# A change to a kernel

A Trainium2 kernel in raw Bass. Each change is traced through the code before it is run; then its result is given, and at the end why.

## The inputs

From the reference program:

~~~python
kernel_name = 'mk_metaformer_d2_conv_nchw256_r4_e4d76e'
~~~

The reference program's inputs, by name, type and shape:

~~~text
x: float32 [8, 64, 24, 24]
L0_conv_w11: float32 [32, 64]
L0_conv_g1: float32 [32]
L0_conv_b1: float32 [32]
L0_conv_m1: float32 [32]
L0_conv_v1: float32 [32]
L0_conv_w12: float32 [64, 496]
L0_conv_g2: float32 [64]
L0_conv_b2: float32 [64]
L0_conv_m2: float32 [64]
L0_conv_v2: float32 [64]
L0_conv_wfc: float32 [64, 128]
L0_conv_bfc: float32 [64]
L0_ffn_Wr: float32 [64, 8]
L0_ffn_br: float32 [8]
L0_ffn_W1: float32 [8, 64, 128]
L0_ffn_b1: float32 [8, 128]
L0_ffn_W2: float32 [8, 128, 64]
L0_ffn_b2: float32 [8, 64]
L0_ffn_gamma: float32 [64]
L0_ffn_beta: float32 [64]
L1_conv_w: float32 [64, 64, 3, 3]
L1_ffn_Wg: float32 [64, 8]
L1_ffn_bg: float32 [8]
L1_ffn_W1: float32 [8, 64, 256]
L1_ffn_b1: float32 [8, 256]
L1_ffn_W2: float32 [8, 256, 64]
L1_ffn_b2: float32 [8, 64]
~~~

## The kernel

This version passes the check below. Parts that the changes do not touch are left out, as marked.

~~~python
from contextlib import ExitStack
import numpy as np
import concourse.bass as bass
from concourse import mybir
BATCH, CH, HT, WD = 8, 64, 24, 24
PIX = HT * WD
MID = 32
EXP = 8
F0 = 128
F1 = 256
HID = F1 // 128
PAIRS = BATCH // 2
COLS = PAIRS * PIX
BANK = 384
TILE = 128
NT = COLS // TILE
NCH = COLS // BANK
CT = BANK // TILE
GROUPS = 2
GCH = NCH // GROUPS
GCOLS = COLS // GROUPS
GTILES = NT // GROUPS
GN = 2 * GTILES
PIECES = 4
PIECE = BANK // PIECES
STATS = 3
STAT = BANK // STATS
HALFPIX = PIX // 2
ROWS = HT // 2
GT = 4
TAPS = 9
PADW = WD + 2
PADN = (HT + 2) * PADW
CAPACITY = -(-BATCH * PIX * 5 // (4 * EXP))
UNITS = EXP * HID
TEAM = 2
TEAMS = EXP // TEAM
BLOCKS = F1 // 64
# ... lines 39 to 41 left out
ALU = mybir.AluOpType
ACT = mybir.ActivationFunctionType
AX = mybir.AxisListType.X
EARLY = {
# ... lines 46 to 53 left out
LATE = {
# ... lines 55 to 57 left out
def places(table):
    out, at = {}, 0
    for name, n in table.items():
        out[name] = (at, at + n)
        at += n
    return out, at
def chunk(c):
    return slice(c * BANK, (c + 1) * BANK)
def tiles(c):
    return range(CT * c, CT * (c + 1))
def chunks_for(p):
    return -(-(p + 1) * PIX // BANK)
def chunks_under(q):
    return -(-(SPANS[q][0] + SPANS[q][1]) // BANK)
def images_for(c):
    return -(-(c + 1) * BANK // PIX)
def images_in(c):
    return c * BANK // PIX
def pieces(c):
    out, a = [], c * BANK
    while a < (c + 1) * BANK:
        p, y0 = a // PIX, a % PIX // WD
        ny = min(HT - y0, ((c + 1) * BANK - a) // WD)
        out.append((p, y0, ny))
        a += ny * WD
    return out
RT_SUM, RT_L1, RT_SOFT1, RT_PICKED, RT_L2, RT_IDX, RT_DIFF, RT_WD, RT_WB, RT_WDT, RT_B2 = 1, 3, 5, 11, 12, 13, 15, 21, 22, 23, 24
GT_LOGITS, GT_APART, GT_ALL = 1, 9, 18
GATE_PIECES = 4
FAR = 3e38
SPANS = [(0, 512), (512, 512), (1024, 512), (1536, 512), (2048, 256)]
STEPS = len(SPANS) * TEAMS * BLOCKS
RING = 2
HELD = 4
BOTH_FROM = 7
GATE_LOADS = [[(0, 2), (2, 4), (4, 8)]] + [[(0, 8)]] * (len(SPANS) - 1)
LN_BANK = [[6, 7, 5, 0, 1, 6], [7, 6, 7, 6, 7, 5]]
BATCHES = [[[0], [1, 2], [3, 4, 5]], [[0, 1, 2], [3, 4], [5]]] + [[[0, 1, 2], [3, 4, 5]]] * 3
ROWS_AT = [0, 3, 6, 6, 6]
SUMS_BANK = [[6, 7, 0], [7, 6, 5]]
AMP_BANK = [2, 3]
Y_BANK = [4, 0]
FC_BANK = [5, 1]
SLOTS = 8
TURNED_BANK = [5, 7]
GROUP_BANK = [0, 6]
CONV_PAIR = [1, 2, 3, 3]
LOGIT_BANK = [5, 6]
TURN_BANK = [6, 7]
def batch_of(i, c):
    return next(b for b, cs in enumerate(BATCHES[i]) if c in cs)
ROOTED = [(0, 0), (0, 1), (0, 2), (1, 0), (1, 1), (1, 2), (2, 1), (3, 0), (3, 1), (4, 0)]
def rooted_by(i, b):
    return len([k for k in range(b + 1) if (i, k) in ROOTED])
def sums_bank(i, b):
    return SUMS_BANK[i][b] if i < 2 else ln_bank(i, BATCHES[i][b][1])
def same_bank(i, c):
    return max([k for k in range(c) if ln_bank(i, k) == ln_bank(i, c)], default=None)
def ln_bank(i, c):
    if (i, c) == (3, 2):
        return GROUP_BANK[1]
    return LN_BANK[i][c] if i < 2 else GROUP_BANK[c // GCH] + (c % GCH + i) % 2
def second_mixture():
    at = [(q, g, b) for q in range(len(SPANS)) for g in range(TEAMS) for b in range(BLOCKS)]
    out = [("hidden", *at[n]) for n in range(2)]
    for n in range(0, STEPS, 2):
        out += [("hidden", *at[k]) for k in range(n + 2, min(n + 4, STEPS))] + [("down", *at[k]) for k in (n, n + 1)]
    return out
ORDER = {
# ... lines 127 to 144 left out
        moments 1 1, moments 1 2, l1 4, l1 5, root 1 0, products 4 3, products 5 3, fc 4, fc 5, moments 1 3, moments 1 4, moments 1 5, root 1 1, root 1 2,
        router, select 0, hidden0 0, select_scaled 0, hidden0 1, hidden0 2, hidden0 3, select 1, hidden0 4, select_scaled 1, hidden0 5, hidden0 6, hidden0 7,
        hidden0 8, hidden0 9, moments 2 0, moments 2 1, moments 2 2, hidden0 10, hidden0 11, hidden0 12, hidden0 13, hidden0 14, hidden0 15, table 0,
        moments 3 0, square 3 1, square 3 2, copy 3 1, copy 3 2, moments 2 3, root 3 0, moments 2 4, moments 2 5, root 2 1, moments 4 0, square 3 3,
        moments 4 1, square 4 2, copy 4 2, copy 3 3, root 4 0, moments 3 4, moments 3 5, root 3 1, table 1, mix 3, gate 0 2, mix 7, moments 4 3, moments 4 4,
        moments 4 5, mix 10, gate 1 2, mix 60,
    """,
    "DVE": """
        root 0 0, constants, spread 0 0, root 0 1, spread 0 1, spread 0 2, l1 0, root 0 2, shifted 0, shifted 1, shifted 2, shifted 3, spread 0 3, spread 0 4,
        l1 1, shifted 4, shifted 5, spread 0 5, shifted 6, shifted 7, shifted 8, shifted 9, spread_l1 0, l1 2, shifted 10, shifted 11, shifted 12, shifted 13,
        shifted 14, shifted 15, shifted 16, shifted 17, shifted 18, shifted 19, shifted 20, l1 3, shifted 21, shifted 22, shifted 23, spread_l1 1, shifted 24,
        shifted 25, fc 0, fc 1, l1 4, shifted 26, shifted 27, shifted 28, shifted 29, shifted 30, shifted 31, shifted 32, spread_l1 2, spread_l1 3, shifted 33,
        shifted 34, shifted 35, shifted 36, shifted 37, fc 2, shifted 38, shifted 39, shifted 40, l1 5, shifted 41, shifted 42, shifted 43, shifted 44,
        shifted 45, shifted 46, shifted 47, root 1 0, fc 3, spread_l1 4, spread 1 0, spread_l1 5, spread 1 1, spread 1 2, fc 4, fc 5, center_w2, root 1 1, root 1 2,
        spread 1 3, spread 1 4, spread 1 5, router, down0 0 1, down0 1 1, root 2 0, spread 2 0, spread 2 1, spread 2 2, down0 2 1, down0 3 1, root 3 0, spread 3 0, spread 3 1, spread 3 2, root 2 1, conv 0, spread 2 3,
        spread 2 4, conv 1, spread 2 5, root 4 0, spread 4 0, spread 4 1, spread 4 2, root 3 1, gate 0 0, gate 0 1, gate 0 2, gate 0 3, turn_all 0,
        spread 3 3, spread 3 4, spread 3 5, conv 2, mix 1, conv 3, mix 1, root 4 1, mix 1, spread 4 3, spread 4 4, spread 4 5, mix 1, gate 1 0, gate 1 1,
        gate 1 2, gate 1 3, mix 1, turn_all 1, mix 15,
    """,
}
def order(engine):
    mix = iter([step for step in second_mixture()
                if engine == "PE" or (engine == "ACT" and step[0] == "hidden")
                or (engine == "DVE" and step[0] == "down" and step[3] == BLOCKS - 1)])
    out = []
    for entry in ORDER[engine].split(","):
        name, *at = entry.split() or [""]
        at = [int(a) for a in at]
        if name == "mix":
            out += [next(mix) for _ in range(at[0])]
        elif name:
            out.append((name, *at))
    return out
def build(nc, x, early_in, mix0_in, late_in, gates_hbm, out):
# ... lines 179 to 182 left out
    with ctx:
        def sb(name, shape, dt=F32):
            return ctx.enter_context(nc.sbuf_tensor(name, shape, dt))
        def sem(name):
            return ctx.enter_context(nc.semaphore(name))
# ... lines 188 to 190 left out
        def E(name, rows=128):
            return early[0:rows, at_e[name][0]:at_e[name][1]]
        def M(name, rows=128):
            return mix0[0:rows, at_m[name][0]:at_m[name][1]]
        def L(name, rows=128):
            return late[0:rows, at_l[name][0]:at_l[name][1]]
        X = sb("X", [128, COLS])
        D = sb("D", [128, COLS])
        Q = sb("Q", [128, COLS])
        N = sb("N", [128, COLS])
# ... lines 201 to 206 left out
        fill = sb("fill", [128, 128])
        eps = sb("eps", [128, 2])
        bnw = sb("bnw", [128, 8])
        unread = sb("unread", [128, 1])
        amp = sb("amp", [128, NCH, 2, BANK])
        amp_flat = amp[:, :, :, :].rearrange("p c h n -> p (c h n)")
        moved = sb("moved", [128, SLOTS, 2, BANK])
        rl1 = sb("rl1", [32 * PIECES, PIECE])
        rl1sq = sb("rl1sq", [32 * PIECES, 2, PIECE])
        h1 = sb("h1", [128, 4, PIX])
        gram = h1[:, :, 0:BANK]
        yraw = sb("yraw", [128, COLS])
        w1sel = sb("w1sel", [128, PAIRS, 2, F0])
        h0 = amp_flat[:, 0:COLS].rearrange("p (s n) -> p s n", s=4)
        tmp = [D[:, 0:512], D[:, 512:1024]]
        w2sum = sb("w2sum", [128, EXP + 1])
        imsum = sb("imsum", [128, 2, PAIRS])
        msum = sb("msum", [128, 2, BATCH])
        r8 = sb("r8", [8, 16, 8])
# ... lines 226 to 247 left out
        PS = ctx.enter_context(nc.psum_tensor("PS", [128, 8, 512], F32))
        def pair(k, n=BANK, lo=0, hi=128):
            return PS[lo:hi, 2 * k:2 * k + 2, 0:n]
        def psum(bank):
            return PS[:, bank, 0:BANK]
        def cols(t, c):
            return t[:, chunk(c)]
        def icols(t, p, lo=0, hi=128):
            return t[lo:hi, p * PIX:(p + 1) * PIX].rearrange("p (j n) -> p j n", j=2)
        def two(t):
            return t.rearrange("p (j n) -> p j n", j=2)
        x_in = [sem(f"x_in{i}") for i in range(PAIRS)]
        first_ld, rows_ld, early_ld, mix0_ld, late_ld = sem("first_ld"), sem("rows_ld"), sem("early_ld"), sem("mix0_ld"), sem("late_ld")
        filled, still, first_x = sem("filled"), sem("still"), sem("first_x")
# ... lines 262 to 264 left out
        root = sem("root")
        rows_zero, sel_zero, sel_done = sem("rows_zero"), sem("sel_zero"), sem("sel_done")
        LN = [{k: sem(f"ln{i}_{k}") for k in
               ("centered", "squared", "copied", "summed", "rooted", "inverted", "spread", "normed")}
              for i in range(5)]
        amp_mm, amp_done = sem("amp_mm"), sem("amp_done")
        moved_in = [sem(f"moved_in{i}") for i in range(SLOTS)]
        moved_sw = [sem(f"moved_sw{i}") for i in range(SLOTS)]
        l1_mm, l1_max, l1_inv, l1_sq, l1_bc = sem("l1_mm"), sem("l1_max"), sem("l1_inv"), sem("l1_sq"), sem("l1_bc")
        turned_mm, gram_done, y_mm, y_copied = sem("turned_mm"), sem("gram_done"), sem("y_mm"), sem("y_copied")
        y_scaled, y_act, fc_mm, x1_done = sem("y_scaled"), sem("y_act"), sem("fc_mm"), sem("x1_done")
        rt, rt_pe, rt_act = sem("rt"), sem("rt_pe"), sem("rt_act")
        w2_less = sem("w2_less")
        sel_w1, sel_w1p, sel_w2, sel_b1 = sem("sel_w1"), sem("sel_w1p"), sem("sel_w2"), sem("sel_b1")
        sel_w2p, sel_b1p = sem("sel_w2p"), sem("sel_b1p")
        f0_mm, f0_act, f0_out, f0_res = sem("f0_mm"), sem("f0_act"), sem("f0_out"), sem("f0_res")
        x2_done = sem("x2_done")
        img0 = sem("img0")
        conv_mm, x3_done = sem("conv_mm"), sem("x3_done")
# ... lines 284 to 290 left out
        def down_bank(m):
            return 6 if m >= BOTH_FROM and m % 2 else 4
        def ring(n):
            return (n + 1) % RING
        def hid(n, half):
            return h2[n // 2 % 2][:, 2 * (n % 2) + half, :]
        def hidden0_pair(n):
            return (0, 1, 3)[n % 3] if n < 8 else (1, 3)[n % 2]
        ov = out.rearrange("(h p) c y z -> h c p (y z)", h=2)
        xv = x.rearrange("(h p) c y z -> p h c (y z)", h=2)
        def landed_by(n):
            return 32 * ((n // GT + 1) // 2)
        def shift_group(queue, landed, c, t, parts):
            n = GT * c + t
            queue.wait_ge(amp_done, 2 * c + 2)
            if n >= SLOTS:
                queue.wait_ge(gram_done, 2 * (n - SLOTS) + 2)
            for s in parts:
                d = shift_of(t, s)
                rows = MID // 2 if d == MID // 2 else MID
                queue.dma_start(moved[MID * s:MID * s + rows, n % SLOTS, :, :], amp[64 * (s // 2) + d:64 * (s // 2) + d + rows, c, :, :]).then_inc(landed[n % SLOTS], 16)
        block = ctx.enter_context(nc.Block())
        @block.sync
        def _(sp):
            sp.dma_start(early[:, 0:at_e["stat_rows"][0]], early_in[:, 0:at_e["stat_rows"][0]]).then_inc(first_ld, 16)
            for p in range(1, PAIRS):
                sp.dma_start(X[0:64, p * PIX:(p + 1) * PIX], xv[p, 0]).then_inc(x_in[p], 16)
                if p == 1:
                    sp.dma_start(early[:, at_e["stat_rows"][0]:at_e["l1_sum"][0]], early_in[:, at_e["stat_rows"][0]:at_e["l1_sum"][0]]).then_inc(rows_ld, 16)
            sp.dma_start(early[:, at_e["l1_sum"][0]:], early_in[:, at_e["l1_sum"][0]:]).then_inc(early_ld, 16)
            sp.dma_start(mix0[:, :], mix0_in).then_inc(mix0_ld, 16)
            for c in range(NCH):
# ... lines 323 to 326 left out
            def gates_to_hbm(g):
                sp.wait_ge(gT_done, 3 * (g + 1))
                dst = gates_hbm[:, GCOLS * g:GCOLS * (g + 1)].rearrange("e (q k n) -> k e q n", q=3, k=3)
                for k in range(3):
                    sp.dma_start(dst[k], gT[32 * k:32 * k + 2 * EXP]).then_inc(gates_out[g], 16)
                sp.wait_ge(gates_out[g], 48)
            def gates_over_channels(q):
                a, n = SPANS[q]
                for k, (e0, e1) in enumerate(GATE_LOADS[q]):
                    for half in range(2):
                        src = gates_hbm[EXP * half + e0:EXP * half + e1, a:a + n].unsqueeze(0).to_broadcast([64, e1 - e0, n])
                        sp.dma_start(gB[q % 2][64 * half:64 * half + 64, e0:e1, 0:n], src).then_inc(gB_in[q][k], 16)
            def store(q):
                a, n = SPANS[q]
                sp.wait_ge(o_add, EXP * (q + 1))
                count = 0
                for p in range(a // PIX, -(-(a + n) // PIX)):
                    lo, hi = max(a, p * PIX), min(a + n, (p + 1) * PIX)
                    for half in range(2):
                        if half == 0 or q < len(SPANS) - 1:
                            sp.dma_start(ov[half][:, p, lo - p * PIX:hi - p * PIX], X[64 * half:64 * half + 64, lo:hi]).then_inc(stored, 16)
                        count += 1
                return count
# ... lines 350 to 362 left out
        def _(pe):
# ... lines 364 to 398 left out
            def unread(n):
                bank, read, count = spare[-1]
                pe.wait_ge(filled, 1)
                pe.wait_ge(read, count)
                for _ in range(n):
                    pe.matmul(PS[:, bank, BANK:BANK + 128], fill[:, :], fill[:, :], start=len(spare) == 1, stop=True, skip_group_check=True)
            def warm(n):
                pe.wait_ge(filled, 1)
                pe.wait_ge(first_ld, 16)
                pe.wait_ge(amp_done, 2 * NCH)
                for _ in range(n):
                    pe.matmul(PS[:, AMP_BANK[1], 0:256], fill[:, :], early[:, 0:256], start=True, stop=True, skip_group_check=True)
            def root_(i, b):
# ... lines 412 to 420 left out
                for k in range(STATS):
                    for j, c in enumerate(cs):
                        a = c * BANK + k * STAT
                        mm = pe.matmul(PS[32 * j:32 * j + 32, bank, BANK:BANK + STAT], mean[:, k], Q[:, a:a + STAT],
                                       start=k == 0, stop=k == STATS - 1, skip_group_check=True)
                mm.then_inc(LN[i]["summed"], 1)
            def spread(i, c):
                b = batch_of(i, c)
                cs = BATCHES[i][b]
                if (i, c) == (0, 0):
                    pe.wait_ge(rows_zero, 1)
                    pe.wait_ge(sel_done, GCH)
                pe.wait_ge(LN[i]["inverted"], b + 1)
                if i != 2:
                    pe.wait_ge(LN[i]["copied"], cs[-1] + 1)
                if (i, c) == (2, GCH):
                    pe.wait_ge(LN[3]["normed"], GCH)
                if i == 3 and c >= GCH:
                    pe.wait_ge(gT_done, 3)
# ... lines 440 to 442 left out
                for k in range(STATS):
                    mm = pe.matmul(PS[:, ln_bank(i, c), k * STAT:(k + 1) * STAT], stat_sel[:, cs.index(c), k],
                                   rows[:, ROWS_AT[i] + b, :], start=True, stop=True, skip_group_check=True)
                mm.then_inc(LN[i]["spread"], 1)
            def amplify(c):
                pe.wait_ge(rows_ld, 16)
                pe.wait_ge(LN[0]["normed"], c + 1)
                if c > 0:
                    pe.wait_ge(amp_done, 2 * c)
                    pe.wait_ge(l1_max, c)
                for half in range(2):
                    q = slice(64 * half, 64 * half + 64)
                    pe.matmul(psum(AMP_BANK[half]), E("w11")[q], N[q, chunk(c)], start=True, stop=True).then_inc(amp_mm, 1)
            def l1(c):
                pe.wait_ge(early_ld, 16)
                pe.wait_ge(amp_done, 2 * c + 2)
                w = E("l1_sum").rearrange("p (k m) -> p k m", k=PIECES)
                for half in range(2):
                    for k in range(PIECES):
                        mm = pe.matmul(PS[32 * k:32 * k + 32, AMP_BANK[0], BANK:BANK + PIECE], w[:, half], amp[:, c, half, k * PIECE:(k + 1) * PIECE],
                                       start=half == 0, stop=half == 1, skip_group_check=True)
                mm.then_inc(l1_mm, 1)
                if c == NCH - 1:
                    spare.append((AMP_BANK[0], l1_max, NCH))
            def turned(t):
                pe.wait_ge(early_ld, 16)
                pe.wait_ge(amp_done, 2)
                pe.wait_ge(LN[0]["normed"], 3)
                w = E("turned").rearrange("p (t m) -> p t m", t=GT)[:, t]
                for half in range(2):
                    if t:
                        pe.wait_ge(gram_done, 2 * (t - 1) + half + 1)
                    pe.matmul(psum(TURNED_BANK[half]), w, amp[:, 0, half, :], start=True, stop=True).then_inc(turned_mm, 1)
            def products(c, t):
                pe.wait_ge(gram_done, 8 * c + 2 * t + 2)
                if t == 0 and c == 1:
                    pe.wait_ge(LN[0]["normed"], 4)
                elif t == 0 and c > 1:
                    pe.wait_ge(y_copied, c - 1)
                w = E("w12").rearrange("p (t o) -> p t o", t=GT)[:, t]
                for half in range(2):
                    mm = pe.matmul(PS[64 * half:64 * half + 64, Y_BANK[c % 2], 0:BANK], w, gram[:, 2 * (t % 2) + half, :],
                                   start=t == 0, stop=t == GT - 1, skip_group_check=True)
                mm.then_inc(y_mm, 1)
                if t == GT - 1 and Y_BANK[c % 2] == spare[-1][0]:
                    spare.append((4, y_copied, c + 1))
            def spread_l1(c):
                pe.wait_ge(l1_sq, c + 1)
                if c == 0:
                    pe.wait_ge(gram_done, 2 * GT)
                if c < 2:
                    pe.wait_ge(LN[0]["normed"], (3, 5)[c])
                else:
                    pe.wait_ge(x1_done, c - 1)
                sel = E("half_rows").rearrange("p (k m) -> p k m", k=PIECES)
                for k in range(PIECES):
                    mm = pe.matmul(PS[:, FC_BANK[c % 2], k * PIECE:(k + 1) * PIECE], sel[:, k], rl1sq[:, c % 2, :], start=True, stop=True,
                                   skip_group_check=True)
                mm.then_inc(l1_bc, 1)
            def fc(c):
                pe.wait_ge(y_act, c + 1)
                pe.matmul(psum(FC_BANK[c % 2]), E("wfcx"), N[:, chunk(c)], start=True, stop=False)
                pe.matmul(psum(FC_BANK[c % 2]), E("wfcy"), yraw[:, chunk(c)], start=False, stop=True).then_inc(fc_mm, 1)
            def route_logits():
                pe.wait_ge(mix0_ld, 16)
                pe.wait_ge(rt, RT_SUM)
                for a in range(2):
                    mm = pe.matmul(PS[0:8, 4, 0:8], msum[:, a, :], M("wr"), start=a == 0, stop=a == 1)
                mm.then_inc(rt_pe, 1)
            def route_loads():
                pe.wait_ge(rt, RT_SOFT1)
                pe.matmul(PS[0:8, 4, 8:16], M("ones8", 8)[:, 0:8], r8[:, 4, :], start=True, stop=True).then_inc(rt_pe, 1)
            def route_picks():
                pe.wait_ge(rt, RT_PICKED)
                pe.matmul(PS[:, 4, 16:32], M("ones8", 8), pickd[:, 0, :, :].rearrange("p b c -> p (b c)"),
                          start=True, stop=True).then_inc(rt_pe, 1)
            def weights():
                pe.wait_ge(rt, RT_WD)
                pe.matmul(PS[:, 5, 32:48], M("ones8", 8), pickd[:, 1, :, :].rearrange("p b c -> p (b c)"),
                          start=True, stop=True)
                pe.matmul(PS[0:8, 5, 0:8], r8[:, 14, :], M("eye8", 8), start=True, stop=True,
                          skip_group_check=True).then_inc(rt_pe, 1)
            def bias():
                pe.wait_ge(rt, RT_WDT)
                pe.wait_ge(w2_less, 4)
                for half in range(2):
                    mm = pe.matmul(PS[64 * half:64 * half + 64, 5, 16:16 + PAIRS], M("b2", 8), wdT[:, PAIRS * half:PAIRS * half + PAIRS],
                                   start=True, stop=True, skip_group_check=True)
                mm.then_inc(rt_pe, 1)
            def hidden0(n):
                p, k = n // 4, n // 2 % 2
# ... lines 534 to 543 left out
                for j in range(2):
                    a = p * PIX + j * HALFPIX
                    for half in range(2):
# ... lines 547 to 549 left out
                        if j == 1:
                            mm.then_inc(f0_mm, 1)
                if n == 0:
                    spare.append((4, rt, RT_IDX))
            def down0(p, k):
# ... lines 555 to 561 left out
                for j in range(2):
                    for half in range(2):
                        mm = pe.matmul(PS[64 * half:64 * half + 64, 4 + j, 0:HALFPIX], w2sel[:, PAIRS * half + p, k, :],
                                       h0[:, 2 * k + half, j * HALFPIX:(j + 1) * HALFPIX], start=k == 0, stop=k == 1,
                                       skip_group_check=True)
                mm.then_inc(f0_out, 1)
                if k == 1:
                    spare.append((4, f0_res, p + 1))
# ... lines 570 to 594 left out
            def logits(g, k):
                pe.wait_ge(late_ld, 16)
                pe.wait_ge(x3_done, PAIRS // GROUPS * (g + 1))
                pe.wait_ge(LN[4]["normed"], GCH * (g + 1) if g else k + 1)
                for t in tiles(GCH * g + k):
                    n = 2 * (t - GTILES * g)
                    mm = pe.matmul(PS[:, LOGIT_BANK[g], EXP * n:EXP * (n + 2)], N[:, t * TILE:(t + 1) * TILE], L("wg"), start=True, stop=True)
                if k == GCH - 1:
                    mm.then_inc(lg_mm, 1)
            def turn_all(g):
                pe.wait_ge(gt, GT_ALL * (g + 1))
                if g == 0:
                    pe.wait_ge(LN[3]["copied"], NCH)
                else:
                    pe.wait_ge(LN[4]["normed"], NCH)
                for t in range(GTILES):
                    mm = pe.matmul(PS[32 * (t % 3):32 * (t % 3) + 32, TURN_BANK[g], t // 3 * TILE:(t // 3 + 1) * TILE],
                                   gw_flat[:, 2 * EXP * t:2 * EXP * (t + 2)], E("ident"), start=True, stop=True, skip_group_check=True)
                mm.then_inc(gT_mm, 3)
            def hidden(q, g, b):
# ... lines 615 to 624 left out
                for half in range(2):
                    rows = slice(64 * half, 64 * half + 64)
                    for r in range(TEAM):
                        u = (TEAM * g + r) * F1 + 64 * b
                        mm = pe.matmul(PS[64 * r:64 * r + 64, 2 * ring(n) + half, 0:w], L("w1")[rows, u:u + 64], N[rows, a:a + w],
                                       start=True, stop=True, skip_group_check=True)
                mm.then_inc(f1_mm, 1)
            def down(q, g, b):
                m = TEAMS * q + g
# ... lines 634 to 647 left out
                for r in range(TEAM):
                    rows = slice(64 * r, 64 * r + 64)
                    for half in range(2):
                        mm = pe.matmul(PS[64 * half:64 * half + 64, down_bank(m) + r, 0:w], L("w2")[rows, u:u + CH],
                                       hid(n, half)[rows, 0:w], start=b == 0, stop=b == BLOCKS - 1, skip_group_check=True)
                mm.then_inc(f1_out, 1)
            part = {"center": center, "root": root_, "spread": spread, "amplify": amplify, "l1": l1, "turned": turned,
                    "products": products, "spread_l1": spread_l1, "fc": fc, "route_logits": route_logits, "route_loads": route_loads,
# ... lines 656 to 662 left out
        def _(act):
            def load_table(function):
                act.activation(unread[:, :], eps[:, 0:1], function)
            def constants():
                for p in range(PAIRS):
                    act.dma_start(X[64:128, p * PIX:(p + 1) * PIX], xv[p, 1]).then_inc(x_in[p], 16)
                act.wait_ge(epsset, 1)
                load_table(ACT.Sqrt)
                act.wait_ge(first_ld, 16)
                act.activation(bnw[:, 0:1], E("bn1")[:, 3:4], ACT.Sqrt, bias=eps[:, 1:2]).then_inc(bn_a, 1)
                act.activation(bnw[:, 4:5], E("bn2")[:, 3:4], ACT.Sqrt, bias=eps[:, 1:2]).then_inc(bn_a, 1)
            def moments(i, c):
                if i == 2:
                    act.wait_ge(f0_res, images_for(c))
                    act.activation(cols(Q, c), cols(D, c), ACT.Square).then_inc(LN[2]["squared"], 1)
                    return
                square(i, c)
                copy(i, c)
            def square(i, c):
                act.wait_ge(LN[i]["centered"], c + 1)
                act.activation(cols(Q, c), psum(ln_bank(i, c)), ACT.Square).then_inc(LN[i]["squared"], 1)
            def copy(i, c):
                act.wait_ge(LN[i]["centered"], c + 1)
                act.activation(cols(D, c), psum(ln_bank(i, c)), ACT.Copy).then_inc(LN[i]["copied"], 1)
            def root_(i, b):
                n = 32 * len(BATCHES[i][b])
                e = 0 if i in (0, 3) else 1
                act.wait_ge(LN[i]["summed"], b + 1)
                act.activation(roots[0:n, ROWS_AT[i] + b, :], PS[0:n, sums_bank(i, b), BANK:BANK + STAT], ACT.Sqrt,
                               bias=eps[0:n, e:e + 1]).then_inc(LN[i]["rooted"], 1)
                if (i, b) == (1, 2):
                    load_table(ACT.Exp)
            def table(function):
                load_table((ACT.Sqrt, ACT.Gelu)[function])
            def amplify(c):
                act.wait_ge(fold, 2)
                for half in range(2):
                    act.wait_ge(amp_mm, 2 * c + half + 1)
                    act.activation(amp[:, c, half, :], psum(AMP_BANK[half]), ACT.Relu, bias=bnw[:, 3:4],
                                   scale=bnw[:, 2:3]).then_inc(amp_done, 1)
            def l1(c):
                act.wait_ge(l1_inv, c + 1)
                act.activation(rl1sq[:, c % 2, :], rl1sq[:, c % 2, :], ACT.Square).then_inc(l1_sq, 1)
            def products(c, t):
                if t == GT - 1:
                    act.wait_ge(y_mm, GT * (c + 1))
                    act.activation(cols(yraw, c), psum(Y_BANK[c % 2]), ACT.Copy).then_inc(y_copied, 1)
            def fc(c):
                act.wait_ge(y_scaled, c + 1)
                act.activation(cols(yraw, c), cols(yraw, c), ACT.Relu, bias=bnw[:, 7:8], scale=bnw[:, 6:7]).then_inc(y_act, 1)
            def router():
                act.wait_ge(rt, RT_L1)
                act.activation(r8[:, 3, :], r8[:, 0, :], ACT.Exp, bias=r8[:, 1, 0:1], accum_out=r8[:, 2, 0:1]).then_inc(rt_act, 1)
                act.wait_ge(rt, RT_L2)
                act.activation(r8[:, 7, :], r8[:, 6, :], ACT.Exp, accum_out=r8[:, 2, 1:2]).then_inc(rt_act, 1)
                load_table(ACT.Gelu)
                act.wait_ge(rt, RT_DIFF)
                act.activation(r8[:, 12, 1:2], r8[:, 12, 0:1], ACT.Tanh, scale=0.5).then_inc(rt_act, 1)
            def select(p):
                act.wait_ge(rt, RT_IDX)
                act.wait_ge(w2_less, 4)
                w2b1 = M("w2b1").rearrange("p (e n) -> p e n", e=EXP)
                for half in range(2):
                    b = PAIRS * half + p
                    for k in range(2):
                        n = 2 * (2 * p + half) + k
                        e = act.value_load(picki[0:1, 2 * b + k:2 * b + k + 1], min_val=0, max_val=EXP - 1)
                        act.activation(w2b1sel[:, n, :], w2b1[:, bass.ds(e, 1), :], ACT.Copy).then_inc(sel_b1, 1)
            def select_scaled(p):
                for half in range(2):
                    b = PAIRS * half + p
                    for k in range(2):
                        n = 2 * (2 * p + half) + k
                        act.wait_ge(sel_b1, n + 1)
                        act.wait_ge(rt, RT_WB)
                        wk = pickb[:, 2 * b + k:2 * b + k + 1]
                        act.activation(w2sel[:, b, k, :], w2b1sel[:, n, 0:CH], ACT.Copy, scale=wk).then_inc(sel_w2, 1)
            def hidden0(n):
                p, k, half = n // 4, n // 2 % 2, n % 2
                act.wait_ge(f0_mm, n + 1)
                act.wait_ge((sel_b1, sel_b1p)[p // 2], 2 * (2 * (p % 2) + half) + k + 1)
                if n >= 4:
                    act.wait_ge(f0_out, 2 * (p - 1) + k + 1)
                act.activation(two(h0[:, 2 * k + half, :]), pair(hidden0_pair(n), HALFPIX), ACT.Gelu,
                               bias=w2b1sel[:, 2 * (2 * p + half) + k, CH:CH + 1]).then_inc(f0_act, 1)
            def gate(g, k):
                if k == 2:
                    act.wait_ge(gt, GT_ALL * g + GT_APART)
                    act.activation(apart[:, 1, :], apart[:, 0, :], ACT.Tanh, scale=0.5).then_inc(gt_act, 1)
            def hidden(q, g, b):
                n = (TEAMS * q + g) * BLOCKS + b
                w = SPANS[q][1]
                act.wait_ge(late_ld, 16)
                if n < HELD:
                    act.wait_ge(f0_out, 2 * PAIRS)
                else:
                    act.wait_ge(f1_out, n - HELD + 1)
                act.wait_ge(f1_mm, n + 1)
                act.activation(h2[n // 2 % 2][:, 2 * (n % 2):2 * (n % 2) + 2, 0:w], pair(ring(n), w), ACT.Gelu,
                               bias=L("b1")[:, BLOCKS * g + b:BLOCKS * g + b + 1]).then_inc(f1_act, 1)
# ... lines 763 to 773 left out
        def _(pool):
            pool.dma_start(X[0:64, 0:PIX], xv[0, 0]).then_inc(first_x, 16)
            pool.memset(stat_sel[:, :, :, :].bitcast(F32), 0.0).then_inc(sel_zero, 1)
            pool.memset(img[:, :, :].rearrange("p b n -> p (b n)"), 0.0).then_inc(img0, 1)
            pool.wait_ge(sel_zero, 1)
            pool.wait_ge(img0, 1)
            pool.wait_ge(rows_ld, 16)
            for j in range(GCH):
                one = slice(32 * j, 32 * j + 32)
                pool.tensor_copy(stat_sel[one, j], E("stat_rows")[one].rearrange("p (k m) -> p k m", k=STATS)).then_inc(sel_done, 1)
            for c in range(1, NCH):
                for t in range(GT):
                    behind = GT * c + t - 2
                    if behind >= GT:
                        pool.wait_ge(moved_in[behind % SLOTS], landed_by(behind))
                    if (c, t) == (1, GT - 1):
                        pool.wait_ge(still, 1)
                    shift_group(pool, moved_sw, c, t, (2, 3))
            pool.wait_ge(img0, 1)
            pool.wait_ge(mix0_ld, 16)
            pool.wait_ge(rt, RT_IDX)
            for p in range(PAIRS):
                b = PAIRS + p
                w1 = M("w1").rearrange("p (e f) -> p e f", e=EXP)
                for k in range(2):
                    e = pool.value_load(picki[0:1, 2 * b + k:2 * b + k + 1], min_val=0, max_val=EXP - 1)
                    pool.tensor_copy(w1sel[64:128, p, k, :], w1[64:128, bass.ds(e, 1), :]).then_inc(sel_w1p, 1)
            pool.wait_ge(sel_w1p, 2 * PAIRS)
            pool.wait_ge(w2_less, 4)
            w2b1 = M("w2b1").rearrange("p (e n) -> p e n", e=EXP)
            for p in range(PAIRS // 2, PAIRS):
                for half in range(2):
                    b = PAIRS * half + p
                    for k in range(2):
                        n = 2 * (2 * (p - PAIRS // 2) + half) + k
                        e = pool.value_load(picki[0:1, 2 * b + k:2 * b + k + 1], min_val=0, max_val=EXP - 1)
                        pool.tensor_copy(w2b1sel[:, 2 * PAIRS + n, :], w2b1[:, bass.ds(e, 1), :]).then_inc(sel_b1p, 1)
                        pool.wait_ge(sel_b1p, n + 1)
                        pool.wait_ge(rt, RT_WB)
                        wk = pickb[:, 2 * b + k:2 * b + k + 1]
                        pool.tensor_scalar(w2sel[:, b, k, :], w2b1sel[:, 2 * PAIRS + n, 0:CH], wk, None, ALU.mult).then_inc(sel_w2p, 1)
        @block.vector
        def _(ve):
# ... lines 817 to 824 left out
            def then(ins, s=rt):
                ins.then_inc(s, 1)
                step[s.name] = step.get(s.name, 0) + 1
                ve.wait_ge(s, step[s.name])
            def constants():
                ve.wait_ge(first_ld, 16)
                ve.wait_ge(bn_a, 2)
                for k, name in enumerate(("bn1", "bn2")):
# ... lines 833 to 839 left out
                    ve.wait_ge(bn_b, 3 * k + 3)
                    ve.tensor_tensor(bnw[:, o + 3:o + 4], b, bnw[:, o + 1:o + 2], ALU.subtract).then_inc(fold, 1)
            def root_(i, b):
                n = 32 * len(BATCHES[i][b])
# ... lines 844 to 863 left out
            def high_and_low(i, b, n, y):
                then(ve.tensor_scalar(high[0:n], y, E("stat_low")[0:n], None, ALU.mult), root)
                ve.tensor_tensor(rows[0:n, ROWS_AT[i] + b, :], y, high[0:n].bitcast(F32), ALU.subtract).then_inc(LN[i]["inverted"], 1)
            def spread(i, c):
                ve.wait_ge(LN[i]["spread"], c + 1)
                if i == 2:
                    ve.wait_ge(f0_res, images_for(c))
# ... lines 871 to 893 left out
                else:
                    ve.tensor_tensor(cols(N, c), psum(ln_bank(i, c)), cols(D, c), ALU.mult).then_inc(LN[i]["normed"], 1)
            def l1(c):
                ve.wait_ge(l1_mm, c + 1)
                if c > 0:
                    ve.wait_ge(l1_inv, c)
                if c > 1:
                    ve.wait_ge(l1_bc, c - 1)
                ve.tensor_scalar(rl1[:, :], PS[0:32 * PIECES, AMP_BANK[0], BANK:BANK + PIECE], 1e-12, None, ALU.max).then_inc(l1_max, 1)
                ve.wait_ge(l1_max, c + 1)
                q = rl1sq[:, c % 2, :]
                ve.reciprocal(q, rl1[:, :]).then_inc(l1_inv, 1)
            def shifted(n):
                c, t, half = n // 8, n // 2 % 4, n % 2
                k = GT * c + t
                ve.wait_ge(amp_done, 2 * c + 2)
                if c == 0:
                    ve.wait_ge(turned_mm, n + 1)
                    src = psum(TURNED_BANK[half])
                else:
                    ve.wait_ge(moved_in[k % SLOTS], landed_by(k))
                    ve.wait_ge(moved_sw[k % SLOTS], landed_by(k))
                    src = moved[:, k % SLOTS, half, :]
                if n >= 4:
                    ve.wait_ge(y_mm, n // 2 - 1)
                ve.tensor_tensor(gram[:, 2 * (t % 2) + half, :], src, amp[:, c, half, :],
                                 ALU.mult).then_inc(gram_done, 1)
            def spread_l1(c):
                ve.wait_ge(y_copied, c + 1)
                ve.wait_ge(l1_bc, c + 1)
                ve.tensor_tensor(cols(yraw, c), psum(FC_BANK[c % 2]), cols(yraw, c), ALU.mult).then_inc(y_scaled, 1)
            def fc(c):
                ve.wait_ge(fc_mm, c + 1)
                ve.scalar_tensor_tensor(out=cols(X, c), in0=psum(FC_BANK[c % 2]), scalar=E("bfc"), in1=cols(X, c),
                                        op0=ALU.add, op1=ALU.add).then_inc(x1_done, 1)
            def center_w2():
                ve.wait_ge(mix0_ld, 16)
                w2b1 = M("w2b1").rearrange("p (e n) -> p e n", e=EXP)
                ve.tensor_reduce(w2sum[:, 0:EXP], w2b1[:, :, 0:CH], AX, ALU.add).then_inc(w2_less, 1)
                ve.tensor_reduce(w2sum[0:8, EXP:EXP + 1], M("b2", 8), AX, ALU.add).then_inc(w2_less, 1)
                ve.wait_ge(w2_less, 2)
                ve.scalar_tensor_tensor(out=w2b1[:, :, 0:CH], in0=w2sum[:, 0:EXP].unsqueeze(2).to_broadcast([128, EXP, CH]), scalar=-1.0 / CH,
                                        in1=w2b1[:, :, 0:CH], op0=ALU.mult, op1=ALU.add).then_inc(w2_less, 1)
                ve.scalar_tensor_tensor(out=M("b2", 8), in0=w2sum[0:8, EXP:EXP + 1].to_broadcast([8, CH]), scalar=-1.0 / CH,
                                        in1=M("b2", 8), op0=ALU.mult, op1=ALU.add).then_inc(w2_less, 1)
# ... lines 939 to 999 left out
            def pick_w1(b, k):
                w1 = M("w1").rearrange("p (e f) -> p e f", e=EXP)
                ve.wait_ge(mix0_ld, 16)
                e = ve.value_load(picki[0:1, 2 * b + k:2 * b + k + 1], min_val=0, max_val=EXP - 1)
                ve.tensor_copy(w1sel[0:64, b, k, :], w1[0:64, bass.ds(e, 1), :]).then_inc(sel_w1, 1)
            def down0(p, k):
                if k == 1:
                    ve.wait_ge(f0_out, 2 * p + 2)
                    ve.scalar_tensor_tensor(out=icols(D, p), in0=pair(2, HALFPIX), scalar=b2sel[:, p:p + 1],
                                            in1=icols(N, p), op0=ALU.add, op1=ALU.add).then_inc(f0_res, 1)
            def conv(p):
                ve.wait_ge(conv_mm, p + 1)
                for j in range(2):
                    a = p * PIX + j * HALFPIX
                    for lo, hi in ([(0, 128)], [(0, 64), (64, 128)])[j]:
                        o = 64 * j - lo if j else 0
                        last = ve.scalar_tensor_tensor(out=X[lo:hi, a:a + HALFPIX], in0=PS[o:o + hi - lo, 2 * CONV_PAIR[p] + j, 0:HALFPIX],
                                                       scalar=1.0 / TAPS, in1=X[lo:hi, a:a + HALFPIX], op0=ALU.mult, op1=ALU.add)
                last.then_inc(x3_done, 1)
# ... lines 1019 to 1056 left out
            def turn_all(g):
                if g:
                    ve.wait_ge(gates_out[0], 48)
                ve.wait_ge(gT_mm, 3 * (g + 1))
                ve.tensor_copy(gT[:, :, :], PS[0:96, TURN_BANK[g], 0:3 * TILE].rearrange("p (q n) -> p q n", q=3)).then_inc(gT_done, 3)
# ... lines 1062 to 1073 left out
                    e = TEAM * g + r
                    ve.scalar_tensor_tensor(out=tmp[r][:, 0:w], in0=PS[:, down_bank(m) + r, 0:w], scalar=L("b2")[:, e:e + 1],
                                            in1=gB[q % 2][:, e, 0:w], op0=ALU.add, op1=ALU.mult).then_inc(o_mul, 1)
                for r in range(TEAM):
                    ve.wait_ge(o_mul, TEAM * m + r + 1)
                    if r:
                        ve.wait_ge(o_add, TEAM * m + r)
                    ve.tensor_tensor(X[:, a:a + w], tmp[r][:, 0:w], X[:, a:a + w], ALU.add).then_inc(o_add, 1)
            part = {"constants": constants, "root": root_, "spread": spread,
                    "l1": l1, "shifted": shifted, "spread_l1": spread_l1, "fc": fc,
                    "center_w2": center_w2, "router": router, "down0": down0, "conv": conv, "gate": gate, "turn_all": turn_all, "down": down}
            for name, *at in order("DVE"):
                if name in part:
                    part[name](*at)
def halves(a):
    return np.concatenate([a, a], axis=0)
def column(v):
    return np.reshape(v, (-1, 1))
def blockdiag(a):
    out = np.zeros((128, 128), np.float32)
    out[0:64, 0:64] = a
    out[64:128, 64:128] = a
    return out
def pack(table, parts):
    at, n = places(table)
    out = np.zeros((128, n), np.float32)
    for name, (a, b) in at.items():
        part = np.asarray(parts[name])
        part = part.reshape(part.shape[0], -1)
        out[0:part.shape[0], a:b] = part
    return out
def shift_of(t, s):
    return GT * t + s + 1
def gram_weights(w12):
    first, second = np.triu_indices(MID, k=1)
    number = np.zeros((MID, MID), np.int64)
    number[first, second] = np.arange(len(first))
    out = np.zeros((128, GT, CH), np.float32)
    for t in range(GT):
        for s in range(4):
            d = shift_of(t, s)
            for i in range(MID if d < MID // 2 else MID // 2):
                j = (i + d) % MID
                out[MID * s + i, t] = w12[:, number[min(i, j), max(i, j)]]
    return out
def packed(v):
    piece_mean = np.zeros((2, 64, STATS, 2, 16), np.float32)
    stat_rows = np.zeros((4, 2, 16, STATS, 2, 64), np.float32)
    for k in range(STATS):
        for half in range(2):
            piece_mean[half, :, k, :, 2 * k + half] = 1 / CH
            stat_rows[:, :, 2 * k + half, k, half, :] = 1
    l1_sum = np.zeros((128, PIECES, 32), np.float32)
    half_rows = np.zeros((4, 32, PIECES, 2, 64), np.float32)
    for k in range(PIECES):
        l1_sum[:, k, k] = MID / 128
        for half in range(2):
            half_rows[k, half, k, half, :] = 1
    turned = np.zeros((128, GT, 4, MID), np.float32)
    for t in range(GT):
        for s in range(4):
            for i in range(MID):
                turned[shift_of(t, s) + i, t, s, i] = 1
    wg = np.zeros((2, 64, 2, EXP), np.float32)
    wg[0, :, 0] = wg[1, :, 1] = v["L1_ffn_Wg"]
    diag = np.zeros((8, BATCH, 2), np.float32)
    diag[np.arange(8), np.arange(8)] = 1
# ... lines 1141 to 1182 left out
def kernel(**inputs):
    import concourse.bacc as bacc
    from concourse.bass_utils import run_bass_kernel_spmd
    v = {name: np.asarray(a) for name, a in inputs.items()}
    early, mix0, late = packed(v)
    arrays = {"x_in": np.ascontiguousarray(v["x"]), "early_in": early, "mix0_in": mix0, "late_in": late}
    nc = bacc.Bacc("TRN2", target_bir_lowering=False, num_devices=1)
    aps = [nc.dram_tensor(name, a.shape, F32, kind="ExternalInput").ap() for name, a in arrays.items()]
    out = nc.dram_tensor("out", (BATCH, CH, HT, WD), F32, kind="ExternalOutput").ap()
    gates_hbm = nc.dram_tensor("gates_hbm", (2 * EXP, COLS), F32, kind="Internal").ap()
    build(nc, *aps, gates_hbm, out)
    return run_bass_kernel_spmd(nc, [arrays], core_ids=[0]).results[0]["out"]
~~~

## The check

Each version is built for the chip and then run in the instruction-level simulator with its race detector on. The run must end, and the outputs must be finite and agree with the reference within bounds. A version can fail by a data race, a semaphore race, a deadlock, NaN or inf, wrong values, a read of memory that it has not written, or a refusal by the build. The simulator fills memory that was never written with NaN and refuses most reads of bytes that still belong to an earlier tile.

## Change 1, to the kernel above

~~~diff
--- before.py
+++ after.py
@@ -151,11 +151,11 @@
     """,
     "DVE": """
         root 0 0, constants, spread 0 0, root 0 1, spread 0 1, spread 0 2, l1 0, root 0 2, shifted 0, shifted 1, shifted 2, shifted 3, spread 0 3, spread 0 4,
-        l1 1, shifted 4, shifted 5, spread 0 5, shifted 6, shifted 7, shifted 8, shifted 9, spread_l1 0, l1 2, shifted 10, shifted 11, shifted 12, shifted 13,
+        l1 1, shifted 4, shifted 5, spread 0 5, shifted 6, shifted 7, l1_split 0, shifted 8, shifted 9, l1_split 1, spread_l1 0, l1 2, shifted 10, shifted 11, shifted 12, shifted 13,
         shifted 14, shifted 15, shifted 16, shifted 17, shifted 18, shifted 19, shifted 20, l1 3, shifted 21, shifted 22, shifted 23, spread_l1 1, shifted 24,
-        shifted 25, fc 0, fc 1, l1 4, shifted 26, shifted 27, shifted 28, shifted 29, shifted 30, shifted 31, shifted 32, spread_l1 2, spread_l1 3, shifted 33,
-        shifted 34, shifted 35, shifted 36, shifted 37, fc 2, shifted 38, shifted 39, shifted 40, l1 5, shifted 41, shifted 42, shifted 43, shifted 44,
-        shifted 45, shifted 46, shifted 47, root 1 0, fc 3, spread_l1 4, spread 1 0, spread_l1 5, spread 1 1, spread 1 2, fc 4, fc 5, center_w2, root 1 1, root 1 2,
+        shifted 25, fc 0, fc 1, l1 4, shifted 26, l1_split 2, shifted 27, shifted 28, l1_split 3, shifted 29, shifted 30, shifted 31, shifted 32, spread_l1 2, spread_l1 3, shifted 33,
+        shifted 34, shifted 35, shifted 36, shifted 37, fc 2, shifted 38, shifted 39, shifted 40, l1 5, shifted 41, shifted 42, shifted 43, shifted 44, l1_split 4,
+        shifted 45, shifted 46, l1_split 5, shifted 47, root 1 0, fc 3, spread_l1 4, spread 1 0, spread_l1 5, spread 1 1, spread 1 2, fc 4, fc 5, center_w2, root 1 1, root 1 2,
         spread 1 3, spread 1 4, spread 1 5, router, down0 0 1, down0 1 1, root 2 0, spread 2 0, spread 2 1, spread 2 2, down0 2 1, down0 3 1, root 3 0, spread 3 0, spread 3 1, spread 3 2, root 2 1, conv 0, spread 2 3,
         spread 2 4, conv 1, spread 2 5, root 4 0, spread 4 0, spread 4 1, spread 4 2, root 3 1, gate 0 0, gate 0 1, gate 0 2, gate 0 3, turn_all 0,
         spread 3 3, spread 3 4, spread 3 5, conv 2, mix 1, conv 3, mix 1, root 4 1, mix 1, spread 4 3, spread 4 4, spread 4 5, mix 1, gate 1 0, gate 1 1,
@@ -213,6 +213,9 @@
         moved = sb("moved", [128, SLOTS, 2, BANK])
         rl1 = sb("rl1", [32 * PIECES, PIECE])
         rl1sq = sb("rl1sq", [32 * PIECES, 2, PIECE])
+        rl1high = sb("rl1high", [32 * PIECES, PIECE], F32R)
+        rl1rows = sb("rl1rows", [32 * PIECES, 2, PIECE], F32R)
+        half_sel = sb("half_sel", [32 * PIECES, PIECES, 128], F32R)
         h1 = sb("h1", [128, 4, PIX])
         gram = h1[:, :, 0:BANK]
         yraw = sb("yraw", [128, COLS])
@@ -271,6 +274,7 @@
         moved_in = [sem(f"moved_in{i}") for i in range(SLOTS)]
         moved_sw = [sem(f"moved_sw{i}") for i in range(SLOTS)]
         l1_mm, l1_max, l1_inv, l1_sq, l1_bc = sem("l1_mm"), sem("l1_max"), sem("l1_inv"), sem("l1_sq"), sem("l1_bc")
+        l1_high, l1_rows, half_done = sem("l1_high"), sem("l1_rows"), sem("half_done")
         turned_mm, gram_done, y_mm, y_copied = sem("turned_mm"), sem("gram_done"), sem("y_mm"), sem("y_copied")
         y_scaled, y_act, fc_mm, x1_done = sem("y_scaled"), sem("y_act"), sem("fc_mm"), sem("x1_done")
         rt, rt_pe, rt_act = sem("rt"), sem("rt_pe"), sem("rt_act")
@@ -487,16 +491,16 @@
                 if t == GT - 1 and Y_BANK[c % 2] == spare[-1][0]:
                     spare.append((4, y_copied, c + 1))
             def spread_l1(c):
-                pe.wait_ge(l1_sq, c + 1)
+                pe.wait_ge(l1_rows, c + 1)
                 if c == 0:
+                    pe.wait_ge(half_done, 1)
                     pe.wait_ge(gram_done, 2 * GT)
                 if c < 2:
                     pe.wait_ge(LN[0]["normed"], (3, 5)[c])
                 else:
                     pe.wait_ge(x1_done, c - 1)
-                sel = E("half_rows").rearrange("p (k m) -> p k m", k=PIECES)
                 for k in range(PIECES):
-                    mm = pe.matmul(PS[:, FC_BANK[c % 2], k * PIECE:(k + 1) * PIECE], sel[:, k], rl1sq[:, c % 2, :], start=True, stop=True,
+                    mm = pe.matmul(PS[:, FC_BANK[c % 2], k * PIECE:(k + 1) * PIECE], half_sel[:, k], rl1rows[:, c % 2, :], start=True, stop=True,
                                    skip_group_check=True)
                 mm.then_inc(l1_bc, 1)
             def fc(c):
@@ -703,6 +707,10 @@
             def l1(c):
                 act.wait_ge(l1_inv, c + 1)
                 act.activation(rl1sq[:, c % 2, :], rl1sq[:, c % 2, :], ACT.Square).then_inc(l1_sq, 1)
+                act.wait_ge(l1_sq, c + 1)
+                if c > 0:
+                    act.wait_ge(l1_rows, c)
+                act.activation(rl1high[:, :], rl1sq[:, c % 2, :], ACT.Copy, scale=E("stat_low")).then_inc(l1_high, 1)
             def products(c, t):
                 if t == GT - 1:
                     act.wait_ge(y_mm, GT * (c + 1))
@@ -781,6 +789,9 @@
             for j in range(GCH):
                 one = slice(32 * j, 32 * j + 32)
                 pool.tensor_copy(stat_sel[one, j], E("stat_rows")[one].rearrange("p (k m) -> p k m", k=STATS)).then_inc(sel_done, 1)
+            pool.wait_ge(sel_done, GCH)
+            pool.wait_ge(early_ld, 16)
+            pool.tensor_copy(half_sel[:, :, :], E("half_rows").rearrange("p (k m) -> p k m", k=PIECES)).then_inc(half_done, 1)
             for c in range(1, NCH):
                 for t in range(GT):
                     behind = GT * c + t - 2
@@ -903,6 +914,11 @@
                 ve.wait_ge(l1_max, c + 1)
                 q = rl1sq[:, c % 2, :]
                 ve.reciprocal(q, rl1[:, :]).then_inc(l1_inv, 1)
+            def l1_split(c):
+                ve.wait_ge(l1_high, c + 1)
+                if c > 1:
+                    ve.wait_ge(l1_bc, c - 1)
+                ve.tensor_tensor(rl1rows[:, c % 2, :], rl1sq[:, c % 2, :], rl1high[:, :].bitcast(F32), ALU.subtract).then_inc(l1_rows, 1)
             def shifted(n):
                 c, t, half = n // 8, n // 2 % 4, n % 2
                 k = GT * c + t
@@ -1080,7 +1096,7 @@
                         ve.wait_ge(o_add, TEAM * m + r)
                     ve.tensor_tensor(X[:, a:a + w], tmp[r][:, 0:w], X[:, a:a + w], ALU.add).then_inc(o_add, 1)
             part = {"constants": constants, "root": root_, "spread": spread,
-                    "l1": l1, "shifted": shifted, "spread_l1": spread_l1, "fc": fc,
+                    "l1": l1, "l1_split": l1_split, "shifted": shifted, "spread_l1": spread_l1, "fc": fc,
                     "center_w2": center_w2, "router": router, "down0": down0, "conv": conv, "gate": gate, "turn_all": turn_all, "down": down}
             for name, *at in order("DVE"):
                 if name in part:
@@ -1126,9 +1142,9 @@
     l1_sum = np.zeros((128, PIECES, 32), np.float32)
     half_rows = np.zeros((4, 32, PIECES, 2, 64), np.float32)
     for k in range(PIECES):
-        l1_sum[:, k, k] = MID / 128
+        l1_sum[:, k, k] = l1_sum[:, k, 16 + k] = MID / 128
         for half in range(2):
-            half_rows[k, half, k, half, :] = 1
+            half_rows[k, half, k, half, :] = half_rows[k, 16 + half, k, half, :] = 1
     turned = np.zeros((128, GT, 4, MID), np.float32)
     for t in range(GT):
         for s in range(4):
~~~

### Trace

1. The diff, hunk by hunk.
 - DVE ORDER: six new entries, l1_split 0 to 5, placed after shifted 7, shifted 9, shifted 26, shifted 28, shifted 44 and shifted 46.
 - New SBUF buffers: `rl1high` [128, 96], `rl1rows` [128, 2, 96] and `half_sel` [128, 4, 128], all F32R.
 - New semaphores: l1_high, l1_rows, half_done.
 - PE spread_l1: waits on l1_rows instead of l1_sq, adds half_done, and multiplies `half_sel` by `rl1rows` into FC_BANK.
 - ACT l1: waits for its own l1_sq and for l1_rows, then writes `rl1high` from `rl1sq` scaled by `stat_low`.
 - Pool: one copy into `half_sel`.
 - DVE: new function l1_split, also added to the `part` table.
 - Host: `l1_sum` and `half_rows` gain a second set of rows at offset 16.

2. Arithmetic of the split. In PE l1 the weights are `w[:, half]`. `l1_sum[:, k, k]` and `l1_sum[:, k, 16 + k]` therefore put the sum for half h in rows h and 16+h of each 32-row group. The other rows are 0, become 1e-12 after the max, then 1e12 after the reciprocal and 1e24 after the square. These are finite, and `half_rows` multiplies them by 0. Does high plus low rebuild the value? If `stat_low` is 0 in rows 0-15 and 1 in rows 16-31, the rows hold the rounded value and the remainder, and `half_rows` sums both. The rows of `stat_low` are in the part of packed that is left out; `stat_rows` is built for four groups of 32, so the printed lines do not contradict it.

3. Operands. PE, ACT, DVE and Pool touch only SBUF in the new lines, apart from the PSUM output of the matmul, which keeps its bank and its 4 × 96 = 384 columns. The Pool copy has no PSUM operand. SBUF growth per partition is 384 + 768 + 2048 = 3200 bytes; the total cannot be formed from the printed lines.

4. First writers. `half_sel` is written by Pool after `pool.wait_ge(early_ld, 16)`, and PE reads it after `pe.wait_ge(half_done, 1)` in trip 0. `rl1high` is written before `then_inc(l1_high, 1)` and read after `ve.wait_ge(l1_high, c + 1)`. `rl1rows` is read after l1_rows reaches c+1. Each read follows its writer. ACT's in-place Square is followed by `act.wait_ge(l1_sq, c + 1)`, so the new Copy does not read stale data.

5. Reuse. Can ACT overwrite `rl1high` while DVE still reads it? `act.wait_ge(l1_rows, c)` requires l1_split c-1 to be complete. Can l1_split overwrite `rl1rows[:, c % 2]` while PE reads it? `ve.wait_ge(l1_bc, c - 1)` requires spread_l1 c-2. Can DVE's reciprocal in l1(c) overwrite `rl1sq[:, c % 2]` under its readers of trip c-2? It also waits for l1_bc at c-1, and spread_l1(c-2) now waits for l1_rows at c-1, which follows both readers. All three are ordered. The last one, however, adds a dependency of l1(c) on l1_split(c-2), to be compared with the DVE order.

6. That comparison, trip by trip. DVE l1(c) has `if c > 1: ve.wait_ge(l1_bc, c - 1)`. The printed spread_l1 is the source of l1_bc, one increment per call. It begins with `pe.wait_ge(l1_rows, c + 1)`, and l1_rows is raised once per l1_split.
 - l1 2 needs l1_bc 1, so spread_l1 0, so l1_rows 1, so l1_split 0. The order has l1_split 0 after shifted 7 and l1 2 after spread_l1 0. This is satisfied.
 - l1 3 needs l1_bc 2, so spread_l1 1, so l1_rows 2, so l1_split 1. It stands after shifted 9, and l1 3 after shifted 20. Satisfied.
 - l1 4 needs l1_bc 3, so spread_l1 2, so l1_rows 3, so l1_split 2. The new line reads `fc 0, fc 1, l1 4, shifted 26, l1_split 2`. The producer stands after the waiter on the same engine.
 - l1 5 needs l1_bc 4, so l1_split 3, placed after shifted 28 and before l1 5. Satisfied, if reached.

7. Can anything else let l1 4 through? l1_bc could reach 3 only by three spread_l1 calls. The third has c = 2 whatever unseen PE order is used, provided calls go in index order; and any three distinct trips include some c ≥ 2, whose wait is at least l1_rows 3. Before l1 4 DVE has issued only l1_split 0 and 1, so l1_rows is at most 2. Could DVE pass the wait and issue l1_split 2 anyway? The Trainium skill's PSUM page states that the VectorE queue is strict FIFO, and the overview page gives each engine its own instruction stream with one program counter, so a wait in the stream holds what follows. The old code avoided this because spread_l1 2 waited for l1_sq 3, which needs only DVE l1 2 and ACT, both upstream of l1 4.

8. The cycle with numbers: DVE is held at l1 4 with l1_bc at 2 and 3 wanted; PE is held at spread_l1 2 with l1_rows at 2 and 3 wanted; l1_split 2 lies two entries further on in DVE's stream. ACT is drawn in too, since l1 3 on ACT wants l1_rows 3. No timing alters this.

9. Remaining places, briefly. ACT's earlier order and PE's order are left out, so whether l1 1 on ACT blocks something that DVE needs before l1_split 0 cannot be settled from the printed lines. ACT's printed tail puts l1 4 after moments 1 2 and l1 5 next. l1 5 waits for l1_rows 5, that is l1_split 4, which follows shifted 44; nothing printed there closes a second cycle. Pool's wait for early_ld depends only on SP's loads.

10. Weighing. The split's data flow and buffer reuse appear ordered, and its numbers are plausible given `stat_low`. The wait of l1 4 on l1_bc 3 against l1_split 2 placed after it is a closed cycle on every schedule, met before any output. The forecast is a deadlock.

Verdict before the run: it deadlocks (chance of passing: 3 in 100).

### Result

The version deadlocked.

~~~text
DeadlockException: Deadlock detected!
simulate(): machine quiescent with 7 timeline(s) still parked — deadlock:
  Core 0: PE waits for DVE, DVE waits for PE.
  Core 0: PE is stuck at I-437 (EventSemaphore, just before kernel.py:503): l1_rows (Sem184) is 2 and must be >= 3. DVE I-3638 (TensorTensor, kernel.py:921) would add 1, but comes 7 instructions after I-3627, where DVE is stuck; 3 more instructions would add to it.
  Core 0: DVE is stuck at I-3627 (EventSemaphore, just before kernel.py:913): l1_mm (Sem178) is 4 and must be >= 5. PE I-457 (Matmult, kernel.py:466) would add 1, but comes 18 instructions after I-437, where PE is stuck; 1 more instruction would add to it.
  Core 0: ACT is stuck at I-2288 (Activation, kernel.py:713): l1_rows (Sem184) is 2 and must be >= 3. DVE I-3638 (TensorTensor, kernel.py:921) would add 1, but comes 7 instructions after I-3627, where DVE is stuck; 3 more instructions would add to it.
  Core 0: PL is stuck at I-3077 (EventSemaphore, just before kernel.py:315): amp_done (Sem161) is 10 and must be >= 12. ACT I-2293 (Activation, kernel.py:705) would add 1, but comes 3 instructions after I-2288, where ACT is stuck; 1 more instruction would add to it.
  Core 0: SP is stuck at I-120 (EventSemaphore, just before kernel.py:315): amp_done (Sem161) is 10 and must be >= 12. ACT I-2293 (Activation, kernel.py:705) would add 1, but comes 3 instructions after I-2288, where ACT is stuck; 1 more instruction would add to it.
~~~

## Trying a fix

Step 6 found `l1_split 2` behind `l1 4`. PE wants l1_rows 3; DVE stops earlier in `l1 4` than step 8 says, at l1_mm 5, whose matmul follows PE's stop. Splits 2 and 3 must precede `l1 4`: PE's left-out order may also put spread_l1 3 before its l1 4.

~~~diff
--- before.py
+++ after.py
@@ -154,5 +154,5 @@
         l1 1, shifted 4, shifted 5, spread 0 5, shifted 6, shifted 7, l1_split 0, shifted 8, shifted 9, l1_split 1, spread_l1 0, l1 2, shifted 10, shifted 11, shifted 12, shifted 13,
         shifted 14, shifted 15, shifted 16, shifted 17, shifted 18, shifted 19, shifted 20, l1 3, shifted 21, shifted 22, shifted 23, spread_l1 1, shifted 24,
-        shifted 25, fc 0, fc 1, l1 4, shifted 26, l1_split 2, shifted 27, shifted 28, l1_split 3, shifted 29, shifted 30, shifted 31, shifted 32, spread_l1 2, spread_l1 3, shifted 33,
+        shifted 25, fc 0, fc 1, l1_split 2, l1_split 3, l1 4, shifted 26, shifted 27, shifted 28, shifted 29, shifted 30, shifted 31, shifted 32, spread_l1 2, spread_l1 3, shifted 33,
         shifted 34, shifted 35, shifted 36, shifted 37, fc 2, shifted 38, shifted 39, shifted 40, l1 5, shifted 41, shifted 42, shifted 43, shifted 44, l1_split 4,
         shifted 45, shifted 46, l1_split 5, shifted 47, root 1 0, fc 3, spread_l1 4, spread 1 0, spread_l1 5, spread 1 1, spread 1 2, fc 4, fc 5, center_w2, root 1 1, root 1 2,
~~~

ACT already stands in its l1 3, so l1_high is 3. `l1_split 2` can run and raise l1_rows to 3, ACT then raises l1_high to 4, and `l1_split 3` follows; their l1_bc waits are met. This frees PE and ACT. The main risk is splits 4 and 5: spread_l1 4 or 5 may stand before the last products in PE's left-out order. The left-out rows of `stat_low` are a smaller risk. A pass is somewhat more likely than not. Chance of passing: 64 in 100.

The patched version passed the check.

The pass confirms that the order was the fault and that splits 4 and 5 close no second cycle; the patched version was not run on a chip. It is a cure. "Splits 2 and 3 must precede `l1 4`" follows from the printed waits for split 2 alone: split 3's place rests on a guess at PE's left-out order and was not tested alone. DVE gives up running `l1 4` and `shifted 26` to 28 ahead of split 3.

## Why change 1 failed

The code and the message decide it: in one engine's stream, an increment may not stand behind a wait that depends on it. Before the change spread_l1 waited for l1_sq, which needs DVE's reciprocal and ACT's Square of the same trip; for trip 2, neither needs DVE's `l1 4`. A chip would likely hang too (not run); the Trainium skill's page on debugging hangs names unsatisfiable semaphore waits as a cause.

The trace in hindsight. The forecast was right, and step 6 decided it by setting `l1_split 2` behind `l1 4`.

Step 8 is false where it says "DVE is held at l1 4 with l1_bc at 2 and 3 wanted". `l1` waits on l1_mm first, and DVE parked there. The l1_bc wait lies behind it and would not have passed either. PE's order is left out, so the l1_mm park could not be read, but the l1_bc cycle could.

The failing run settles step 9's doubt about the early trips, since `l1_split 0` and 1 had run. The patched version's pass bears out that no second cycle follows and that the split's numbers, left open in step 2, stay within the bounds.

To carry over. When a stage is split so that a consumer waits for a new instruction on a hand-ordered engine, check that the new instruction stands before every wait on that engine that needs the consumer, or anything queued behind the consumer. Read the waits in the order they are issued.
